# A change to a kernel

A Trainium2 kernel in Tile. Each change is traced through the code before it is run; then its result is given, and at the end why.

## The inputs

The reference program's inputs, by name, type and shape:

~~~text
L0_attn_hidden_states: float32 [8, 256, 128]
L0_attn_Wq: float32 [256, 128]
L0_attn_Wk: float32 [256, 128]
L0_attn_Wv: float32 [1024, 128]
L0_attn_Wo: float32 [128, 1024]
L0_attn_g_weight: float32 [64]
L0_ffn_gate_w: float32 [2, 128]
L0_ffn_w1: float32 [2, 128, 512]
L0_ffn_b1: float32 [2, 512]
L0_ffn_w2: float32 [2, 512, 128]
L0_ffn_b2: float32 [2, 128]
L0_ffn_sw1: float32 [128, 512]
L0_ffn_sb1: float32 [512]
L0_ffn_sw2: float32 [512, 128]
L0_ffn_sb2: float32 [128]
L1_attn_W_qkv: float32 [128, 384]
L1_attn_W_o: float32 [128, 128]
L1_ffn_Wg: float32 [8, 128]
L1_ffn_W1: float32 [8, 256, 128]
L1_ffn_W2: float32 [8, 256, 128]
L1_ffn_W3: float32 [8, 128, 256]
~~~

## The kernel

This version passes the check below. Parts that the changes do not touch are left out, as marked.

~~~python
import math
from contextlib import ExitStack
import numpy as np
import concourse.bass as bass
import concourse.tile as tile
from concourse import mybir
from concourse.masks import make_identity
# ... lines 8 to 13 stand in the diff
P = 128
B, T, D = 8, 256, 128
NT = B * T // P
TG = 4
NG = NT // TG
GW = TG * P
NH = 16
FD = 16
HD = 64
DH = 8
# ... lines 24 to 35 stand in the diff
    theta = np.float32(1.0) / np.float32(10000.0) ** freqs
    ang = np.arange(T, dtype=np.float32)[:, None] * theta[None, :]
    p = np.arange(P)
    c = np.zeros((P, C_END), np.float32)
    c[:, C_COS : C_COS + T] = np.cos(ang)[:, p % half].T
    sign = np.where(p % DH < half, -1.0, 1.0).astype(np.float32)
    c[:, C_SIN : C_SIN + T] = np.sin(ang)[:, p % half].T * sign[:, None]
    for j in range(2):
        c[:, C_M2 + j] = (p // FD) % 2 == j
    for j in range(4):
# ... lines 46 to 59 stand in the diff
    small,
    b2,
    w1,
    w2,
# ... lines 64 to 90 stand in the diff
        t = xpool.tile([P, TG, D], F32, tag="x", name=f"x0_{g}")
        nc.sync.dma_start(
# ... lines 93 to 106 stand in the diff
    b2_sb = load(b2, D, "b2", nc.gpsimd)
# ... lines 108 to 116 stand in the diff
    nc.vector.tensor_copy(ident_bf, ident)
    def blocks(name, inside, outside, lower):
        t = wpool.tile([P, SC], F32, tag="at", name=name)
        nc.gpsimd.memset(t, inside)
        for c in (0, 256):
            nc.gpsimd.affine_select(
                out=t[:, c : c + P],
                in_=t[:, c : c + P],
                compare_op=ALU.is_ge,
                fill=outside,
                base=0,
                pattern=[[-1 if lower else 1, P]],
# ... lines 129 to 143 stand in the diff
        return t
    eps_ln = column("eps_ln", LN_EPS)
    eps_rms = column("eps_rms", RMS_EPS)
    rt_half = column("rt_half", math.sqrt(0.5))
    wo_sb = cpool.tile([P, 8, D], F32, tag="wo", name="wo_sb")
    nc.vector.tensor_scalar_mul(
        wo_sb.rearrange("p c d -> p (c d)"), wo_raw, sml[:, S_G : S_G + 1]
    )
    ones3 = cpool.tile([3, P], F32, tag="ones3", name="ones3")
    nc.gpsimd.memset(ones3, 1.0)
    bsum = cpool.tile([P, D], F32, tag="bsum", name="bsum")
    pb = bank("pb")
    nc.tensor.matmul(pb[:, :D], ones3, b2_sb, start=True, stop=True)
    nc.vector.tensor_copy(bsum, pb[:, :D])
    def transposed(src, name, eng):
        pt = bank(f"pt_{name}")
        for t in range(TG):
            nc.tensor.transpose(pt[:, t * P : (t + 1) * P], src[:, t, :], ident)
        dst = gpool.tile([P, GW], F32, tag="xT", name=f"xT_{name}")
        if eng is nc.scalar:
            nc.scalar.copy(dst, pt)
# ... lines 165 to 171 stand in the diff
            nc.vector.bn_stats(st, r[:, t, :])
            nc.vector.bn_aggr(mv[:, t, :], st)
        sd = spool.tile([P, TG], F32, tag="sd", name=f"sd_{name}")
# ... lines 175 to 181 stand in the diff
                r[:, t, :],
                mv[:, t, 0:1],
                rs[:, t : t + 1],
                ALU.subtract,
                ALU.mult,
# ... lines 187 to 321 stand in the diff
        for t in range(TG):
            nc.tensor.matmul(
                pg[:, 2 * t : 2 * t + 2],
                xT[:, t * P : (t + 1) * P],
                sml[:, S_GW : S_GW + 2],
                start=True,
                stop=True,
            )
        sc = spool.tile([P, TG, 2], F32, tag="sc", name=f"sc_{g}")
# ... lines 331 to 342 stand in the diff
            e = (2, 0, 1)[n]
            h[e] = hpool.tile([P, 4, GW], F32, tag="hid", name=f"h_{g}_{e}")
            for c in range(4):
                k = 4 * e + c
                ph = ps_s.tile([P, GW], F32, tag="s", name=f"ph_{g}_{k}")
                nc.tensor.matmul(
                    ph, w1_sb[:, k * P : (k + 1) * P], src, start=True, stop=True
                )
                bias = sml[:, S_B1 + k : S_B1 + k + 1]
                if c % 2 == 0:
                    nc.scalar.activation(h[e][:, c, :], ph, AF.Relu, bias=bias)
# ... lines 354 to 357 left out
        po = ps_a.tile([P, TG, D], F32, tag="a", name=f"pf_{g}")
# ... lines 359 to 371 left out
    def attention1():
        nmx, mTs, prs, aug, ysb, state, rs = {}, {}, {}, {}, {}, {}, {}
        maxima = [
            lpool.tile([P, 2, P], F32, tag=f"mx{i}", name=f"mx{i}", bufs=1) for i in range(2)
# ... lines 376 to 383 left out
        rows = [slice(32 * i, 32 * i + 32) for i in range(4)]
        def pairs(name):
            return [
                ps_q.tile([P, 2, 512], F32, tag="q", name=f"{name}_{h}") for h in range(2)
            ]
        def inputs(g):
            rot = {}
            qT = lpool.tile([P, GW], F32, tag="rq", name=f"rq_{g}")
            kr = lpool.tile([P, GW], F32, tag="rk", name=f"rk_{g}", bufs=1)
            kT = gpool.tile([P, 4, GW], F32, tag="kT", name=f"kr_{g}")
            state[g] = qT, kT, vaug[g % 2]
            def turn():
                rot["x"] = transposed(xs[g], f"b{g}", nc.scalar)
            def rotated(n, part):
                w, tab = ((wqkv_sb, C_COS), (wsw_sb, C_SIN))[part]
                pq = bank(f"pr_{g}_{n}_{part}")
# ... lines 400 to 402 left out
                t = lpool.tile([P, 2, T], F32, tag="part", name=f"part_{g}_{n}{part}", bufs=3)
# ... lines 404 to 422 left out
            def values():
                pv = bank(f"pw_{g}")
                for t in range(TG):
                    nc.tensor.matmul(
                        pv[:, t * P : (t + 1) * P],
                        rot["x"][:, t * P : (t + 1) * P],
                        wqkv_sb[:, 2 * P : 3 * P],
                        start=True,
                        stop=True,
                    )
                nc.scalar.copy(
                    vaug[g % 2][:, :, :, 0:DH].rearrange("p t h d -> p (t h) d"),
                    pv.rearrange("p (n d) -> p n d", d=DH),
                )
# ... lines 437 to 488 left out
        def weights(b, part):
# ... lines 490 to 507 left out
            pr = hpool.tile([P, 4, 512], F32, tag="hid", name=f"pr_{b}{part}")
            for h in range(2):
# ... lines 510 to 512 left out
                nc.gpsimd.affine_select(
# ... lines 514 to 517 left out
                    base=0,
                    pattern=[[0, 2 * n], [1, P]],
                    channel_multiplier=-1,
# ... lines 521 to 542 left out
        def turned(b, q):
            pt = bank(f"pyt_{b}{q}")
# ... lines 545 to 558 left out
        def ended(b):
            g, s = b // 2, b % 2
            y = aug.pop(b)
            pt = bank(f"pyu_{b}")
            for q in range(2):
                nc.tensor.transpose(pt[:, q * P : (q + 1) * P], y[:, q, :], ident)
            yT = lpool.tile([P, T], F32, tag="y1T", name=f"y1T_{b}")
            nc.scalar.copy(yT, pt[:, :T])
            po = bank(f"pz_{b}")
            for q in range(2):
                nc.tensor.matmul(
                    po[:, q * P : (q + 1) * P],
                    yT[:, q * P : (q + 1) * P],
# ... lines 572 to 575 left out
            if s == 0:
                rs[g] = gpool.tile([P, TG, D], F32, tag="r", name=f"r2_{g}")
            nc.vector.tensor_add(
                rs[g][:, 2 * s : 2 * s + 2, :],
                po[:, : 2 * P].rearrange("p (q d) -> p q d", q=2),
# ... lines 581 to 588 stand in the diff
        def more(n=1):
            for _ in range(n):
                if work:
                    f, *a = work.pop(0)
                    f(*a)
        for b in range(-1, B + 2):
            a_, w_, e_, z_ = b + 1 < B and b + 1 >= 0, 0 <= b < B, 0 <= b - 1 < B, 0 <= b - 2 < B
            if b >= 0 and b % 2 == 0 and b // 2 + 1 < NG:
                work += inputs(b // 2 + 1)
# ... lines 598 to 625 left out
    def gates(g, x3):
        xT = transposed(x3, f"g{g}", nc.vector)
# ... lines 628 to 638 left out
        shape = [P, TG, E, E]
        other = s.unsqueeze(2).broadcast_to(shape)
        own = s.unsqueeze(3).broadcast_to(shape)
        gt = spool.tile(shape, F32, tag="gt", name=f"gt_{g}", bufs=2)
# ... lines 643 to 652 left out
        rank = spool.tile([P, TG, E], F32, tag="rank", name=f"rank_{g}")
        nc.vector.tensor_reduce(rank, gt, AX.X, ALU.add)
        top = spool.tile([P, TG, 1], F32, tag="top", name=f"top_{g}")
        nc.vector.tensor_reduce(top, s, AX.X, ALU.max)
        nc.vector.tensor_sub(s, s, top.broadcast_to([P, TG, E]))
        ex = spool.tile([P, TG, E], F32, tag="ex", name=f"ex_{g}")
        nc.scalar.activation(ex, s, AF.Exp)
        num = spool.tile([P, TG, E], F32, tag="num", name=f"num_{g}")
        nc.vector.scalar_tensor_tensor(num, rank, 2.0, ex, ALU.is_lt, ALU.mult)
        den = spool.tile([P, TG, 1], F32, tag="gden", name=f"gden_{g}")
        nc.vector.tensor_reduce(den, num, AX.X, ALU.add)
        rec = spool.tile([P, TG, 1], F32, tag="grec", name=f"grec_{g}")
# ... lines 665 to 671 stand in the diff
        for e in range(E):
            h = hpool.tile([P, 2, GW], F32, tag="hid", name=f"hh_{g}_{e}")
# ... lines 674 to 682 stand in the diff
                nc.vector.tensor_mul(h[:, c, :], ph[:, 1, :], sl)
            po = bank(f"pu_{g}_{e}")
            for t in range(TG):
                for c in range(2):
                    fc = 2 * e + c
# ... lines 688 to 694 stand in the diff
            for t in range(TG):
                nc.vector.scalar_tensor_tensor(
                    r[:, t, :],
                    po[:, t * P : (t + 1) * P],
                    gate[:, t, e : e + 1],
                    x3[:, t, :] if e == 0 else r[:, t, :],
                    ALU.mult,
                    ALU.add,
                )
        y = layernorm(r, f"o{g}")
# ... lines 705 to 717 stand in the diff
        tc.tile_pool(name="ps_a", bufs=1, space=bass.MemoryType.PSUM) as ps_a,
        tc.tile_pool(name="ps_m", bufs=1, space=bass.MemoryType.PSUM) as ps_m,
        tc.manual_schedule(engines={mybir.EngineType.PE}),
    ):
        attention1()
# ... lines 723 to 732 stand in the diff
    "small",
    "b2",
    "w1",
    "w2",
# ... lines 737 to 744 stand in the diff
def laid_out(i):
    def chunks(w, n):
        return w.reshape(n, P, -1).transpose(1, 0, 2).reshape(P, -1)
    w1 = np.concatenate([i["L0_ffn_w1"], i["L0_ffn_sw1"][None]])
    w2 = np.concatenate([i["L0_ffn_w2"], i["L0_ffn_sw2"][None]])
    b1 = np.concatenate([i["L0_ffn_b1"], i["L0_ffn_sb1"][None]])
    qkv = i["L1_attn_W_qkv"]
# ... lines 752 to 759 stand in the diff
                i["L1_ffn_Wg"].T,
                b1.reshape(12, P).T,
                np.tile(i["L0_attn_g_weight"], 2)[:, None],
            ],
            1,
        ),
        "b2": np.concatenate([i["L0_ffn_b2"], i["L0_ffn_sb2"][None]]),
        "w1": w1.transpose(1, 0, 2).reshape(P, -1),
        "w2": chunks(w2.reshape(12 * P, D), 12),
# ... lines 769 to 776 stand in the diff
def kernel(**inputs):
    import concourse.bacc as bacc
    from concourse.bass_utils import run_bass_kernel_spmd
    given = laid_out({k: np.asarray(v) for k, v in inputs.items()})
    nc = bacc.Bacc("TRN2", target_bir_lowering=False, num_devices=1)
    arrays, args = {}, []
    for name in _ORDER:
        a = np.ascontiguousarray(given[name])
        arrays[f"in_{name}"] = a
        args.append(
            nc.dram_tensor(
# ... lines 788 to 790 left out
    args.append(nc.dram_tensor("out_0", (B * T, D), F32, kind="ExternalOutput").ap())
# ... lines 792 to 795 left out
~~~

## The check

Each version is built for the chip and then run in the instruction-level simulator with its race detector on. The run must end, and the outputs must be finite and agree with the reference within bounds. A version can fail by a data race, a semaphore race, a deadlock, NaN or inf, wrong values, a read of memory that it has not written, or a refusal by the build. The simulator fills memory that was never written with NaN and refuses most reads of bytes that still belong to an earlier tile. Tile gives a tile its slot at its first write; tiles of one tag take their slots in the order in which the code first writes them, while other ready work may be reordered; a deadlock over slots is found when the kernel is built. The race detector takes semaphore waits and drains, with what follows from them, as order. Queue order serves between TensorE's matmuls and transposes, except in the row-tile case below; on another engine it does not order a compute instruction's write after an earlier compute instruction's read, whatever the distance. It also counts as data races, when nothing orders them, two engines on one PSUM bank and 32-partition quadrant, reads included; two matmuls from different row tiles of one tiling mode into one bank and quadrant; and two Pool instructions in which different Q7 cores both read or both write the same 16 partitions, the cores being counted from each operand's start partition. A wait on an engine's compute instruction covers its earlier compute instructions. Most reads of SBUF or PSUM bytes last written under another tensor's name are refused, padding included.

## Change 1, to the kernel above

~~~diff
--- before.py
+++ after.py
@@ -8,6 +8,7 @@
 from concourse._compat import with_exitstack
 F32 = mybir.dt.float32
 BF16 = mybir.dt.bfloat16
+I32 = mybir.dt.int32
 AF = mybir.ActivationFunctionType
 ALU = mybir.AluOpType
 AX = mybir.AxisListType
@@ -24,12 +25,17 @@
 HID = 512
 E, F = 8, 256
 NFC = E * F // P
+SG = NG - 1
+ST = SG * TG
+SN = 2 * ST + E - 1
+SW = D + 4
 SC = 3 * P
 NEG = -1e30
 LN_EPS = 1e-5
 RMS_EPS = 1e-5
+HEADS = [8 * f + 2 * i + j for f in range(2) for j in range(2) for i in range(4)]
 S_GW, S_WG, S_B1, S_G = 0, 2, 10, 22
-C_COS, C_SIN, C_M2, C_M4, C_TRI, C_PICK, C_END = 0, 256, 512, 514, 518, 582, 1094
+C_COS, C_SIN, C_M2, C_M4, C_TRI, C_TWO, C_SEL, C_PICK, C_FULL, C_TILE, C_DEST, C_END = 0, 256, 512, 514, 518, 582, 614, 742, 1254, 1266, 1297, 1321
 def shape_constants():
     half = DH // 2
     freqs = np.arange(half, dtype=np.float32) / np.float32(half)
@@ -46,14 +52,22 @@
         c[:, C_M4 + j] = (p // DH) % 4 == j
     e = np.arange(E)
     c[:, C_TRI : C_TRI + E * E] = (e[None, :] < e[:, None]).reshape(1, -1)
+    for j in range(2):
+        c[j * HD : (j + 1) * HD, C_TWO + j] = 1.0
+        c[p % 32 == j, C_SEL + j * HD : C_SEL + (j + 1) * HD] = 1.0
     for j in range(4):
         c[p % 32 == j, C_PICK + j * P : C_PICK + (j + 1) * P] = 1.0
+    c[:, C_FULL : C_FULL + ST] = P * np.arange(ST)
+    c[:, C_TILE : C_TILE + SN] = np.arange(SN)
+    tr = np.arange(2 * ST)
+    c[:, C_DEST : C_DEST + 2 * ST] = 2 * ((tr // 2)[None, :] * P + p[:, None]) + tr % 2
     return c
 @with_exitstack
 def network(
     ctx: ExitStack,
     tc: tile.TileContext,
     x,
+    xt,
     wqk,
     wv,
     wo,
@@ -64,27 +78,28 @@
     wqkv,
     wsw,
     wo1,
-    e1,
-    e2,
+    e12,
     e3,
     consts,
     out,
 ):
     nc = tc.nc
     early = ExitStack()
+    dram = ctx.enter_context(tc.tile_pool(name="dram", bufs=1, space=bass.MemoryType.DRAM))
     cpool = ctx.enter_context(tc.tile_pool(name="const", bufs=1))
     xpool = ctx.enter_context(tc.tile_pool(name="x", bufs=8))
     gpool = ctx.enter_context(tc.tile_pool(name="group", bufs=2))
     hpool = ctx.enter_context(tc.tile_pool(name="hidden", bufs=4))
-    wpool = ctx.enter_context(tc.tile_pool(name="work", bufs=3))
     spool = ctx.enter_context(tc.tile_pool(name="stat", bufs=4))
-    ps_s = early.enter_context(tc.tile_pool(name="ps_s", bufs=2, space=bass.MemoryType.PSUM))
-    ps_a = early.enter_context(tc.tile_pool(name="ps_a", bufs=1, space=bass.MemoryType.PSUM))
+    layer0 = ExitStack()
+    wpool = layer0.enter_context(tc.tile_pool(name="work", bufs=3))
+    lpool = layer0.enter_context(tc.tile_pool(name="layer0", bufs=2))
+    ps_a = early.enter_context(tc.tile_pool(name="ps_a", bufs=2, space=bass.MemoryType.PSUM))
     ps_m = early.enter_context(tc.tile_pool(name="ps_m", bufs=2, space=bass.MemoryType.PSUM))
     def bank(name):
         return ps_m.tile([P, 512], F32, tag="m", name=name)
-    def load(src, cols, name, eng):
-        t = cpool.tile([src.shape[0], cols], F32, tag=name, name=name)
+    def load(src, cols, name, eng, pool=cpool):
+        t = pool.tile([src.shape[0], cols], F32, tag=name, name=name)
         eng.dma_start(t, src)
         return t
     def load_x(g):
@@ -93,14 +108,20 @@
             t, x[g * GW : (g + 1) * GW, :].rearrange("(t p) d -> p t d", p=P)
         )
         return t
-    xs = {0: load_x(0)}
+    def load_xt(g):
+        t = lpool.tile([P, GW], F32, tag="xt", name=f"xt_{g}", bufs=NG)
+        nc.sync.dma_start(t, xt[:, g * GW : (g + 1) * GW])
+        return t
+    xts = {0: load_xt(0)}
     wqk_sb = load(wqk, 512, "wqk", nc.scalar)
     cst = load(consts, C_END, "cst", nc.gpsimd)
     wv_sb = load(wv, 1024, "wv", nc.scalar)
     sml = load(small, 23, "sml", nc.gpsimd)
     wo_raw = hpool.tile([P, 8 * D], F32, tag="hid", name="wo_raw")
     nc.scalar.dma_start(wo_raw, wo)
+    xs = {0: load_x(0)}
     for g in range(1, NG):
+        xts[g] = load_xt(g)
         xs[g] = load_x(g)
     w1_sb = load(w1, 3 * HID, "w1", nc.sync)
     w2_sb = load(w2, 3 * HID, "w2", nc.sync)
@@ -108,9 +129,6 @@
     wqkv_sb = load(wqkv, 3 * D, "wqkv", nc.gpsimd)
     wsw_sb = load(wsw, 2 * D, "wsw", nc.gpsimd)
     wo1_sb = load(wo1, D, "wo1", nc.gpsimd)
-    e1_sb = load(e1, E * F, "e1", nc.sync)
-    e2_sb = load(e2, E * F, "e2", nc.sync)
-    e3_sb = load(e3, E * F, "e3", nc.sync)
     ident = cpool.tile([P, P], F32, tag="ident", name="ident")
     make_identity(nc, ident)
     ident_bf = cpool.tile([P, P], BF16, tag="ident_bf", name="ident_bf")
@@ -129,15 +147,37 @@
                 channel_multiplier=1 if lower else -1,
             )
         return t
-    causal = cpool.tile([P, 2, SC], F32, tag="causal", name="causal")
+    causal = cpool.tile([P, 2 * P], F32, tag="causal", name="causal")
     c1 = blocks("c1", 1.0, 0.0, False)
     for a in range(2):
-        nc.vector.tensor_copy(causal[:, a, :], c1)
+        nc.vector.tensor_copy(causal[:, a * P : (a + 1) * P], c1[:, 0:P])
     neg = blocks("neg", 0.0, NEG, True)
     mask = cpool.tile([P, 4 * P], BF16, tag="mask", name="mask")
     for j in range(4):
         nc.vector.tensor_copy(mask[:, j * P : (j + 1) * P], neg[:, 0:P])
     pick = cst[:, C_PICK : C_PICK + 4 * P].rearrange("p (j k) -> p j k", j=4)
+    before = cpool.tile([P, P], BF16, tag="before", name="before")
+    nc.gpsimd.memset(before, 1.0)
+    nc.gpsimd.affine_select(
+        out=before,
+        in_=before,
+        compare_op=ALU.is_ge,
+        fill=0.0,
+        base=-1,
+        pattern=[[1, P]],
+        channel_multiplier=-1,
+    )
+    ones_bf = cpool.tile([P, P], BF16, tag="ones_bf", name="ones_bf")
+    nc.gpsimd.memset(ones_bf, 1.0)
+    slots = dram.tile([SN * P, SW], F32, tag="slots", name="slots")
+    answers = dram.tile([2 * ST * P, D], F32, tag="answers", name="answers")
+    empty = cpool.tile([P, SW], F32, tag="empty", name="empty")
+    nc.gpsimd.memset(empty, 0.0)
+    nc.gpsimd.memset(empty[:, D + 1 : D + 2], 1e6)
+    fill = nc.sync.dma_start(
+        slots.rearrange("(t p) w -> p t w", p=P),
+        empty.unsqueeze(1).broadcast_to([P, SN, SW]),
+    )
     def column(name, value):
         t = cpool.tile([P, 1], F32, tag=name, name=name)
         nc.gpsimd.memset(t, value)
@@ -165,7 +205,7 @@
         else:
             nc.vector.tensor_copy(dst, pt)
         return dst
-    def layernorm(r, name):
+    def layernorm(r, name, y=None):
         mv = spool.tile([P, TG, 2], F32, tag="mv", name=f"mv_{name}")
         for t in range(TG):
             st = spool.tile([P, 6], F32, tag="bn", name=f"bn_{name}_{t}")
@@ -175,7 +215,8 @@
         nc.scalar.activation(sd, mv[:, :, 1], AF.Sqrt, bias=eps_ln)
         rs = spool.tile([P, TG], F32, tag="rs", name=f"rs_{name}")
         nc.vector.reciprocal(rs, sd)
-        y = xpool.tile([P, TG, D], F32, tag="x", name=f"x_{name}")
+        if y is None:
+            y = xpool.tile([P, TG, D], F32, tag="x", name=f"x_{name}")
         for t in range(TG):
             nc.vector.tensor_scalar(
                 y[:, t, :],
@@ -187,135 +228,218 @@
             )
         return y
     SQ_SCALE = 0.25 * math.sqrt(0.5)
-    def attention0_inputs(g):
-        xT = transposed(xs[g], f"a{g}", nc.scalar)
-        qT = lpool.tile([P, 2, GW], F32, tag="qT", name=f"qT_{g}")
-        kT = gpool.tile([P, 4, GW], F32, tag="kT", name=f"kT_{g}")
-        for f in range(2):
-            pq = bank(f"pq_{g}_{f}")
-            nc.tensor.matmul(
-                pq, wqk_sb[:, f * P : (f + 1) * P], xT, start=True, stop=True
-            )
-            nc.scalar.copy(qT[:, f, :], pq)
-            pk = bank(f"pk_{g}_{f}")
-            nc.tensor.matmul(
-                pk, wqk_sb[:, (2 + f) * P : (3 + f) * P], xT, start=True, stop=True
-            )
-            for j in range(2):
-                nc.vector.tensor_scalar_mul(
-                    kT[:, 2 * f + j, :], pk, cst[:, C_M2 + j : C_M2 + j + 1]
-                )
-        v = []
-        for t in range(TG):
-            if t % 2 == 0:
-                v.append(hpool.tile([P, 2, NH * HD], F32, tag="hid", name=f"v_{g}_{t}"))
+    def attention0():
+        two = cst[:, C_TWO : C_TWO + 32]
+        sel = cst[:, C_SEL : C_SEL + P]
+        xsum = spool.tile([P, B], F32, tag="xsum", name="xsum", bufs=1)
+        vsum = spool.tile([P, 8, B], F32, tag="vsum", name="vsum", bufs=1)
+        rsT = [
+            lpool.tile([P, 512], F32, tag=f"rsT{i}", name=f"rsT{i}", bufs=1) for i in range(2)
+        ]
+        for t in rsT:
+            nc.gpsimd.memset(t, 0.0)
+        qTs, kTs, vs, ys, y2s, ats, pys, rs0 = {}, {}, {}, {}, {}, {}, {}, {}
+        def project(g):
+            xT = xts[g]
+            qTs[g] = lpool.tile([P, 2, GW], F32, tag="qT", name=f"qT_{g}")
+            kTs[g] = gpool.tile([P, 4, GW], F32, tag="kT", name=f"kT_{g}")
+            vs[g] = [
+                hpool.tile([P, 2, NH * HD], F32, tag="hid", name=f"v_{g}_{s}") for s in range(2)
+            ]
+            def queries(f):
+                pq = bank(f"pq_{g}_{f}")
+                nc.tensor.matmul(
+                    pq, wqk_sb[:, f * P : (f + 1) * P], xT, start=True, stop=True
+                )
+                nc.scalar.copy(qTs[g][:, f, :], pq)
+            def keys(f):
+                pk = bank(f"pk_{g}_{f}")
+                nc.tensor.matmul(
+                    pk, wqk_sb[:, (2 + f) * P : (3 + f) * P], xT, start=True, stop=True
+                )
+                for j in range(2):
+                    nc.vector.tensor_scalar_mul(
+                        kTs[g][:, 2 * f + j, :], pk, cst[:, C_M2 + j : C_M2 + j + 1]
+                    )
+            def values(t, hf):
+                pv = bank(f"pv_{g}_{t}_{hf}")
+                w = slice(hf * 512, (hf + 1) * 512)
+                nc.tensor.matmul(
+                    pv, xT[:, t * P : (t + 1) * P], wv_sb[:, w], start=True, stop=True
+                )
+                nc.scalar.copy(vs[g][t // 2][:, t % 2, w], pv)
+            out = []
             for hf in range(2):
-                pv = bank(f"pv_{g}_{t}_{hf}")
-                nc.tensor.matmul(
-                    pv,
-                    xT[:, t * P : (t + 1) * P],
-                    wv_sb[:, hf * 512 : (hf + 1) * 512],
+                out += [(queries, hf), (keys, hf), (values, 0, hf), (values, 1, hf)]
+            out += [(values, t, hf) for hf in range(2) for t in (2, 3)]
+            return out
+        def sums():
+            for g in range(NG):
+                nc.vector.tensor_reduce(
+                    xsum[:, 2 * g : 2 * g + 2],
+                    xts[g].rearrange("p (s q t) -> p s q t", q=2, t=P)[:, :, 0, :],
+                    AX.X,
+                    ALU.add,
+                )
+            pc = bank("pc")
+            for c in range(8):
+                nc.tensor.matmul(
+                    pc[:, c * B : (c + 1) * B],
+                    wv_sb[:, c * P : (c + 1) * P],
+                    xsum,
                     start=True,
                     stop=True,
                 )
-                nc.scalar.copy(v[-1][:, t % 2, hf * 512 : (hf + 1) * 512], pv)
-        return qT, kT, v
-    def attention0_scores(g, s, f, j, ip, qT, kT):
-        ps = ps_s.tile([P, 2, 512], F32, tag="s", name=f"s_{g}{s}{f}{j}{ip}")
-        c = s * T
-        for a in range(2):
-            r = slice(32 * (2 * ip + a), 32 * (2 * ip + a) + 32)
-            nc.tensor.matmul(
-                ps[:, a, 0:256],
-                kT[r, 2 * f + j, c : c + P],
-                qT[r, f, c : c + T],
-                start=True,
-                stop=True,
-            )
-            nc.tensor.matmul(
-                ps[:, a, 256:384],
-                kT[r, 2 * f + j, c + P : c + T],
-                qT[r, f, c + P : c + T],
-                start=True,
-                stop=True,
-            )
-        sq = lpool.tile([P, 2, SC], F32, tag="sq", name=f"sq_{g}{s}{f}{j}{ip}")
-        nc.scalar.activation(sq, ps[:, :, :SC], AF.Square, bias=rt_half, scale=SQ_SCALE)
-        at = wpool.tile([P, 2, SC], F32, tag="at", name=f"at_{g}{s}{f}{j}{ip}")
-        nc.vector.scalar_tensor_tensor(at, sq, 0.5, causal, ALU.add, ALU.mult)
-        return at
-    def attend(ps, at, a, vals, col, width):
-        o = slice(col, col + width)
-        nc.tensor.matmul(ps[:, 0, o], at[:, a, 0:P], vals(0), start=True, stop=True)
-        nc.tensor.matmul(ps[:, 1, o], at[:, a, P : 2 * P], vals(0), start=True, stop=False)
-        nc.tensor.matmul(ps[:, 1, o], at[:, a, 2 * P : SC], vals(1), start=False, stop=True)
-    def attention0_half(g, s, f, qT, kT, v):
-        py = ps_a.tile([P, 2, 512], F32, tag="a", name=f"py_{g}{s}{f}")
-        steps = [(j, ip) for j in range(2) for ip in range(2)]
-        ahead = attention0_scores(g, s, f, *steps[0], qT, kT)
-        for n, (j, ip) in enumerate(steps):
-            at = ahead
-            if n + 1 < len(steps):
-                ahead = attention0_scores(g, s, f, *steps[n + 1], qT, kT)
-            for a in range(2):
-                hh = 2 * (2 * ip + a) + j
-                h = 8 * f + hh
-                attend(
-                    py,
-                    at,
-                    a,
-                    lambda m, h=h: v[s][:, m, h * HD : (h + 1) * HD],
-                    hh * HD,
-                    HD,
-                )
-        y = lpool.tile([P, 2, 512], F32, tag="y", name=f"y_{g}{s}{f}")
-        nc.scalar.copy(y, py)
-        y2 = lpool.tile([P, 2, 512], F32, tag="y2", name=f"y2_{g}{s}{f}")
-        nc.gpsimd.tensor_mul(y2, y, y)
-        ss = spool.tile([P, 16], F32, tag="ss", name=f"ss_{g}{s}{f}")
-        nc.vector.tensor_reduce(
-            ss, y2.rearrange("p q (h e) -> p (q h) e", e=HD), AX.X, ALU.add
-        )
-        sd = spool.tile([P, 16], F32, tag="sdr", name=f"sdr_{g}{s}{f}")
-        nc.scalar.activation(sd, ss, AF.Sqrt, bias=eps_rms, scale=1.0 / HD)
-        rs = spool.tile([P, 16], F32, tag="rsr", name=f"rsr_{g}{s}{f}")
-        nc.vector.reciprocal(rs, sd)
-        yn = lpool.tile([P, 2, 512], F32, tag="yn", name=f"yn_{g}{s}{f}")
-        nc.vector.tensor_mul(
-            yn.rearrange("p q (h e) -> p (q h) e", e=HD),
-            y.rearrange("p q (h e) -> p (q h) e", e=HD),
-            rs.unsqueeze(2).broadcast_to([P, 16, HD]),
-        )
-        yT = lpool.tile([P, 2, 512], F32, tag="yT", name=f"yT_{g}{s}{f}", bufs=3)
-        for q in range(2):
-            pt = bank(f"pyt_{g}{s}{f}{q}")
-            for c in range(4):
-                nc.tensor.transpose(
-                    pt[:, c * P : (c + 1) * P], yn[:, q, c * P : (c + 1) * P], ident
-                )
-            nc.scalar.copy(yT[:, q, :], pt)
-        return yT
-    def attention0(g):
-        qT, kT, v = attention0_inputs(g)
-        r = gpool.tile([P, TG, D], F32, tag="r", name=f"r0_{g}")
-        for s in range(2):
-            yT = [attention0_half(g, s, f, qT, kT, v) for f in range(2)]
-            po = bank(f"po_{g}{s}")
-            for q in range(2):
-                for c in range(8):
-                    nc.tensor.matmul(
-                        po[:, q * P : (q + 1) * P],
-                        yT[c // 4][:, q, (c % 4) * P : (c % 4 + 1) * P],
-                        wo_sb[:, c, :],
-                        start=(c == 0),
-                        stop=(c == 7),
-                    )
+            nc.vector.tensor_scalar_mul(
+                vsum.rearrange("p c b -> p (c b)"), pc[:, : 8 * B], 0.5
+            )
+        def scores(n):
+            b, f, j = n // 4, n // 2 % 2, n % 2
+            g, c = b // 2, (b % 2) * T
+            qT, kT = qTs[g], kTs[g]
+            ps = ps_q.tile([P, 4, 512], F32, tag="q", name=f"s_{n}")
+            rows = [slice(32 * i, 32 * i + 32) for i in range(4)]
+            for i, r in enumerate(rows):
+                nc.tensor.matmul(
+                    ps[:, i, 0:SC].rearrange("p (a q) -> p a q", q=P)[:, 0::2, :],
+                    kT[r, 2 * f + j, c : c + P],
+                    qT[r, f, c : c + T].rearrange("p (a q) -> p a q", q=P),
+                    start=True,
+                    stop=True,
+                )
+            for i, r in enumerate(rows):
+                nc.tensor.matmul(
+                    ps[:, i, P : 2 * P],
+                    kT[r, 2 * f + j, c + P : c + T],
+                    qT[r, f, c + P : c + T],
+                    start=True,
+                    stop=True,
+                )
+            at = wpool.tile([P, 4, SC], F32, tag="at", name=f"at_{n}")
+            nc.scalar.activation(at, ps[:, :, 0:SC], AF.Square, bias=rt_half, scale=SQ_SCALE)
+            nc.vector.scalar_tensor_tensor(
+                at[:, :, 0 : 2 * P],
+                at[:, :, 0 : 2 * P],
+                0.5,
+                causal.unsqueeze(1).broadcast_to([P, 4, 2 * P]),
+                ALU.add,
+                ALU.mult,
+            )
+            ats[n] = at
+        def attend0(n):
+            b, s = n // 4, n % 4
+            at, v = ats.pop(n), vs[b // 2][b % 2]
+            py = ps_a.tile([P, 2, 2, P], F32, tag="a", name=f"py_{n}")
+            for cc in range(2):
+                for part in range(2):
+                    for hh in range(2):
+                        i = 2 * cc + hh
+                        o = slice(HD * hh, HD * hh + HD)
+                        w = slice((4 * s + i) * HD, (4 * s + i + 1) * HD)
+                        if part == 0:
+                            nc.tensor.matmul(
+                                py[o, cc],
+                                v[:, 0, w],
+                                at[:, i, :].rearrange("p (a q) -> p a q", q=P)[:, 0::2, :],
+                                start=True,
+                                stop=False,
+                            )
+                        else:
+                            nc.tensor.matmul(
+                                py[o, cc, 1],
+                                v[:, 1, w],
+                                at[:, i, P : 2 * P],
+                                start=False,
+                                stop=True,
+                            )
+            y = lpool.tile([P, 2, 2, P], F32, tag="y", name=f"y_{n}", bufs=9)
+            nc.scalar.copy(y[:, :, 0, :], py[:, :, 0, :])
             nc.vector.tensor_add(
-                r[:, 2 * s : 2 * s + 2, :],
-                po[:, : 2 * P].rearrange("p (q d) -> p q d", q=2),
-                xs[g][:, 2 * s : 2 * s + 2, :],
-            )
-        return layernorm(r, f"a{g}")
+                y[:, :, 1, :],
+                py[:, :, 1, :],
+                vsum[:, 2 * s : 2 * s + 2, b : b + 1].broadcast_to([P, 2, P]),
+            )
+            y2 = lpool.tile([P, 512], F32, tag="y2", name=f"y2_{n}", bufs=4)
+            yf = y.rearrange("p c q t -> p (c q t)")
+            nc.gpsimd.tensor_mul(y2, yf, yf)
+            ys[n], y2s[n] = yf, y2
+        def norms(b):
+            pm = bank(f"pss_{b}")
+            for s in range(4):
+                nc.tensor.matmul(
+                    pm[32 * s : 32 * s + 32, :], two, y2s.pop(4 * b + s), start=True, stop=True
+                )
+            st = lpool.tile([P, 512], F32, tag="st", name=f"st_{b}", bufs=1)
+            nc.vector.transpose(st, pm)
+            sd = spool.tile([P, 16, 2], F32, tag="sdr", name=f"sdr_{b}")
+            nc.scalar.activation(
+                sd,
+                st.rearrange("p (k r) -> p k r", r=32)[:, :, 0:2],
+                AF.Sqrt,
+                bias=eps_rms,
+                scale=1.0 / HD,
+            )
+            rt = rsT[b % 2]
+            nc.vector.reciprocal(rt.rearrange("p (k r) -> p k r", r=32)[:, :, 0:2], sd)
+            rs = lpool.tile([P, 512], F32, tag="rs", name=f"rs_{b}", bufs=1)
+            nc.vector.transpose(rs, rt)
+            rs0[b] = rs
+        def scaled(b, s):
+            pb = bank(f"pbc_{b}{s}")
+            r = slice(32 * s, 32 * s + 32)
+            nc.tensor.matmul(pb, sel[r, :], rs0[b][r, :], start=True, stop=True)
+            yn = ys.pop(4 * b + s)
+            nc.vector.tensor_mul(yn, yn, pb)
+            ys[b, s] = yn.rearrange("p (c t) -> p c t", c=2)
+        def outputs(b, q):
+            g, t = b // 2, 2 * (b % 2) + q
+            if q == 0:
+                pys[b] = bank(f"po_{b}")
+            po = pys[b][:, q * P : (q + 1) * P]
+            for c in range(8):
+                nc.tensor.matmul(
+                    po,
+                    ys[b, c // 2][:, c % 2, q * P : (q + 1) * P],
+                    wo_sb[:, c, :],
+                    start=(c == 0),
+                    stop=(c == 7),
+                )
+            if t == 0:
+                rs0["r", g] = gpool.tile([P, TG, D], F32, tag="r", name=f"r0_{g}")
+            r = rs0["r", g]
+            nc.vector.tensor_add(r[:, t, :], po, xs[g][:, t, :])
+            if t == TG - 1:
+                xs[g] = layernorm(r, f"a{g}")
+        n_steps = 4 * B
+        work = project(0)
+        for f, *a in work[:4]:
+            f(*a)
+        sums()
+        work = work[4:]
+        for n in range(n_steps + 8):
+            if n < n_steps:
+                if n % 8 == 2 and n // 8 + 1 < NG:
+                    work += project(n // 8 + 1)
+                scores(n)
+            if 1 <= n <= n_steps:
+                attend0(n - 1)
+            for _ in range(2):
+                if work:
+                    f, *a = work.pop(0)
+                    f(*a)
+            b, k = (n - 5) // 4, (n - 5) % 4
+            if 0 <= b < B:
+                if k == 0:
+                    norms(b)
+                if k == 1:
+                    scaled(b, 0)
+                    scaled(b, 1)
+                if k == 2:
+                    scaled(b, 2)
+                    scaled(b, 3)
+                    outputs(b, 0)
+                if k == 3:
+                    outputs(b, 1)
     def ffn0(g, x1):
         xT = transposed(x1, f"f{g}", nc.vector)
         pg = bank(f"pg_{g}")
@@ -331,12 +455,12 @@
         nc.vector.tensor_copy(sc.rearrange("p t e -> p (t e)"), pg[:, : 2 * TG])
         first = spool.tile([P, TG, 1], F32, tag="first", name=f"first_{g}")
         nc.vector.tensor_tensor(first, sc[:, :, 0:1], sc[:, :, 1:2], ALU.is_ge)
-        xm = gpool.tile([P, TG, D], F32, tag="xm", name=f"xm_{g}", bufs=1)
+        xm = midpool.tile([P, TG, D], F32, tag="xm", name=f"xm_{g}", bufs=1)
         nc.vector.tensor_mul(xm, x1, first.broadcast_to([P, TG, D]))
         x0T = transposed(xm, f"m{g}", nc.scalar)
-        x1T = gpool.tile([P, GW], F32, tag="x1T", name=f"x1T_{g}", bufs=1)
+        x1T = midpool.tile([P, GW], F32, tag="x1T", name=f"x1T_{g}", bufs=1)
         nc.gpsimd.tensor_sub(x1T, xT, x0T)
-        res = gpool.tile([P, TG, D], F32, tag="res", name=f"res_{g}")
+        res = midpool.tile([P, TG, D], F32, tag="res", name=f"res_{g}")
         nc.gpsimd.tensor_add(res, x1, bsum.unsqueeze(1).broadcast_to([P, TG, D]))
         h = [None] * 3
         for n, src in enumerate((xT, x0T, x1T)):
@@ -581,8 +705,18 @@
                 xs[g][:, 2 * s : 2 * s + 2, :],
             )
             if s == 1:
-                xs[g] = layernorm(rs[g], f"b{g}")
+                if g < SG:
+                    pays[g] = [
+                        route.tile([P, TG, SW], F32, tag=f"pay{g}{r}", name=f"pay{g}{r}")
+                        for r in range(2)
+                    ]
+                    xs[g] = layernorm(rs[g], f"b{g}", pays[g][0][:, :, 0:D])
+                    nc.scalar.copy(pays[g][1][:, :, 0:D], xs[g])
+                else:
+                    xs[g] = layernorm(rs[g], f"b{g}")
                 gate[g] = gates(g, xs[g])
+                if g == SG - 1:
+                    gate["nets"] = routed(chosen, ranked, pays)
         for f, *a in inputs(0):
             f(*a)
         work = []
@@ -665,7 +799,228 @@
         nc.vector.reciprocal(rec, den)
         gate = cpool.tile([P, TG, E], F32, tag=f"gate{g}", name=f"gate_{g}")
         nc.vector.tensor_mul(gate, num, rec.broadcast_to([P, TG, E]))
+        if g < SG:
+            ts = slice(g * TG, (g + 1) * TG)
+            nc.vector.tensor_single_scalar(chosen[:, ts, :], rank, 2.0, op=ALU.is_lt)
+            for n in range(2):
+                nc.vector.tensor_single_scalar(
+                    ranked[:, ts, n, :], rank, float(n), op=ALU.is_equal
+                )
+            w = spool.tile([P, TG, 2, E], F32, tag="gw", name=f"gw_{g}")
+            nc.vector.tensor_mul(
+                w, ranked[:, ts], gate.unsqueeze(2).broadcast_to([P, TG, 2, E])
+            )
+            for n in range(2):
+                meta = pays[g][n]
+                nc.vector.tensor_reduce(meta[:, :, D : D + 1], w[:, :, n, :], AX.X, ALU.add)
+                nc.vector.tensor_copy(
+                    meta[:, :, D + 1],
+                    cst[:, C_DEST + 2 * g * TG + n : C_DEST + 2 * (g + 1) * TG : 2],
+                )
         return gate
+    def routed(chosen, ranked, pays):
+        n = ST
+        pc = bank("pc1")
+        pcv = pc[:, : E * (n + 1)].rearrange("p (t e) -> p t e", e=E)
+        nc.tensor.matmul(
+            pc[:, : E * (n + 1)],
+            before,
+            chosen.rearrange("p t e -> p (t e)"),
+            start=True,
+            stop=False,
+        )
+        for t in range(n):
+            nc.tensor.matmul(
+                pcv[:, t + 1 :, :],
+                ones_bf,
+                chosen[:, t : t + 1, :].broadcast_to([P, n - t, E]),
+                start=False,
+                stop=(t == n - 1),
+            )
+        cnt = spool.tile([P, n + 1, E], F32, tag="cnt", name="cnt", bufs=1)
+        nc.vector.tensor_copy(cnt, pcv)
+        q = spool.tile([P, E, n], F32, tag="cq", name="cq", bufs=1)
+        nc.vector.tensor_tensor(
+            q,
+            cnt[:, n, :].unsqueeze(2).broadcast_to([P, E, n]),
+            cst[:, C_FULL : C_FULL + n].unsqueeze(1).broadcast_to([P, E, n]),
+            ALU.is_gt,
+        )
+        tiles = spool.tile([P, E], F32, tag="tiles", name="tiles", bufs=1)
+        nc.vector.tensor_reduce(tiles, q, AX.X, ALU.add)
+        w = spool.tile([P, E, E], F32, tag="cw", name="cw", bufs=1)
+        nc.vector.tensor_tensor(
+            w,
+            tiles.unsqueeze(1).broadcast_to([P, E, E]),
+            cst[:, C_TRI : C_TRI + E * E].rearrange("p (a b) -> p a b", a=E),
+            ALU.mult,
+        )
+        base = spool.tile([P, E], F32, tag="base", name="base", bufs=1)
+        nc.vector.tensor_reduce(base, w, AX.X, ALU.add)
+        place = spool.tile([P, n, E], F32, tag="place", name="place", bufs=1)
+        nc.vector.scalar_tensor_tensor(
+            place,
+            base.unsqueeze(1).broadcast_to([P, n, E]),
+            float(P),
+            cnt[:, 0:n, :],
+            ALU.mult,
+            ALU.add,
+        )
+        pick2 = spool.tile([P, n, 2, E], F32, tag="pick2", name="pick2", bufs=1)
+        nc.vector.tensor_tensor(
+            pick2, ranked, place.unsqueeze(2).broadcast_to([P, n, 2, E]), ALU.mult
+        )
+        slot = spool.tile([P, n, 2], F32, tag="slot", name="slot", bufs=1)
+        nc.vector.tensor_reduce(slot, pick2, AX.X, ALU.add)
+        slot_i = spool.tile([P, n, 2], I32, tag="slot_i", name="slot_i", bufs=1)
+        nc.vector.tensor_copy(slot_i, slot)
+        nc.vector.tensor_add(base, base, tiles)
+        u = spool.tile([P, SN, E], F32, tag="cu", name="cu", bufs=1)
+        nc.vector.tensor_tensor(
+            u,
+            base.unsqueeze(1).broadcast_to([P, SN, E]),
+            cst[:, C_TILE : C_TILE + SN].unsqueeze(2).broadcast_to([P, SN, E]),
+            ALU.is_le,
+        )
+        nets = spool.tile([P, SN], F32, tag="nets", name="nets", bufs=1)
+        nc.vector.tensor_reduce(nets, u, AX.X, ALU.add)
+        nets_i = spool.tile([P, SN], I32, tag="nets_i", name="nets_i", bufs=1)
+        nc.vector.tensor_scalar_min(nets_i, nets, float(E - 1))
+        scatters = []
+        for t in range(n):
+            for r in range(2):
+                i = nc.gpsimd.indirect_dma_start(
+                    out=slots,
+                    out_offset=bass.IndirectOffsetOnAxis(ap=slot_i[:, t, r : r + 1], axis=0),
+                    in_=pays[t // TG][r][:, t % TG, :],
+                    in_offset=None,
+                )
+                apart(i, "slots")
+        return nets_i
+    def apart(i, group):
+        tc.declare_no_dep(i.ins, group=group, reason="each row is written once")
+        tc.add_to_no_dep_group(group, i.ins)
+    def networks(nets_i):
+        xg, xT, h, hT, di = {}, {}, {}, {}, {}
+        n_chunks = -(-SN // TG)
+        n_pairs = -(-SN // 2)
+        net = {}
+        def fetch(c):
+            k = min(TG, SN - c * TG)
+            xg[c] = lpool.tile([P, TG, SW], F32, tag="xg", name=f"xg_{c}", bufs=4)
+            nc.sync.dma_start(
+                xg[c][:, :k, :],
+                slots[c * GW : c * GW + k * P, :].rearrange("(t p) w -> p t w", p=P),
+            )
+            di[c] = spool.tile([P, TG], I32, tag="di", name=f"di_{c}")
+            nc.gpsimd.tensor_copy(di[c][:, :k], xg[c][:, :k, D + 1])
+        def turn_in(c):
+            k = min(TG, SN - c * TG)
+            pt = bank(f"px_{c}")
+            for t in range(k):
+                nc.tensor.transpose(pt[:, t * P : (t + 1) * P], xg[c][:, t, 0:D], ident)
+            xT[c] = gpool.tile([P, GW], F32, tag="xT", name=f"xTs_{c}")
+            nc.vector.tensor_copy(xT[c][:, : k * P], pt[:, : k * P])
+        def up(m):
+            ph = ps_s.tile([P, 2, 512], F32, tag="s", name=f"pg_{m}")
+            k = min(2, SN - 2 * m)
+            for a in range(k):
+                i = 2 * m + a
+                net[i] = nc.values_load(
+                    nets_i[0:1, i : i + 1],
+                    engines=[mybir.EngineType.PE],
+                    min_val=0,
+                    max_val=E - 1,
+                    skip_runtime_bounds_check_because="a count of at most 8, and no more than 7",
+                )
+                nc.tensor.matmul(
+                    ph[:, a, :],
+                    xT[i // TG][:, (i % TG) * P : (i % TG + 1) * P],
+                    e12_sb[:, bass.ds(net[i], 1), :].rearrange("p e f -> p (e f)"),
+                    start=True,
+                    stop=True,
+                )
+            sl = lpool.tile([P, 2, F], F32, tag="sl", name=f"sg_{m}")
+            nc.scalar.activation(sl[:, :k], ph[:, :k, 0:F], AF.Silu)
+            h[m] = lpool.tile([P, 2, F], F32, tag="hg", name=f"hg_{m}")
+            nc.vector.tensor_mul(h[m][:, :k], ph[:, :k, F : 2 * F], sl[:, :k])
+        def turn(m):
+            k = min(2, SN - 2 * m)
+            pt = bank(f"ph_{m}")
+            for a in range(k):
+                for c in range(2):
+                    w = slice((2 * a + c) * P, (2 * a + c + 1) * P)
+                    nc.tensor.transpose(pt[:, w], h[m][:, a, c * P : (c + 1) * P], ident)
+            hT[m] = lpool.tile([P, 4, P], F32, tag="hT", name=f"hT_{m}")
+            nc.scalar.copy(
+                hT[m][:, : 2 * k].rearrange("p a q -> p (a q)"), pt[:, : 2 * k * P]
+            )
+        def down(m):
+            k = min(2, SN - 2 * m)
+            po = bank(f"pd_{m}")
+            yg = lpool.tile([P, 2, D], F32, tag="yg", name=f"yg_{m}", bufs=4)
+            for a in range(k):
+                i = 2 * m + a
+                for c in range(2):
+                    nc.tensor.matmul(
+                        po[:, a * P : (a + 1) * P],
+                        hT[m][:, 2 * a + c, :],
+                        e3_sb[:, bass.ds(net[i], 1), c * D : (c + 1) * D].rearrange(
+                            "p e d -> p (e d)"
+                        ),
+                        start=(c == 0),
+                        stop=(c == 1),
+                    )
+            for a in range(k):
+                i = 2 * m + a
+                c, t = i // TG, i % TG
+                gt = xg[c][:, t, D : D + 1]
+                if a == 0:
+                    nc.vector.tensor_scalar_mul(yg[:, a, :], po[:, a * P : (a + 1) * P], gt)
+                else:
+                    nc.scalar.activation(
+                        yg[:, a, :], po[:, a * P : (a + 1) * P], AF.Copy, scale=gt
+                    )
+                j = nc.gpsimd.indirect_dma_start(
+                    out=answers,
+                    out_offset=bass.IndirectOffsetOnAxis(ap=di[c][:, t : t + 1], axis=0),
+                    in_=yg[:, a, :],
+                    in_offset=None,
+                    bounds_check=2 * ST * P - 1,
+                    oob_is_err=False,
+                )
+                apart(j, "answers")
+        for c in range(min(3, n_chunks)):
+            fetch(c)
+        turn_in(0)
+        for m in range(n_pairs + 2):
+            if m < n_pairs:
+                up(m)
+            if m % 2 == 0:
+                c = m // 2
+                if c + 3 < n_chunks:
+                    fetch(c + 3)
+                if c + 1 < n_chunks:
+                    turn_in(c + 1)
+            if 0 <= m - 1 < n_pairs:
+                turn(m - 1)
+            if m - 2 >= 0:
+                down(m - 2)
+    def joined(g, x3):
+        yb = lpool.tile([P, TG, 2, D], F32, tag="yb", name=f"yb_{g}")
+        nc.sync.dma_start(
+            yb,
+            answers[2 * g * GW : 2 * (g + 1) * GW, :].rearrange(
+                "(t p r) d -> p t r d", t=TG, r=2
+            ),
+        )
+        r = gpool.tile([P, TG, D], F32, tag="r", name=f"r3_{g}")
+        nc.gpsimd.tensor_add(r, x3, yb[:, :, 0, :])
+        nc.vector.tensor_add(r, r, yb[:, :, 1, :])
+        y = layernorm(r, f"o{g}")
+        nc.sync.dma_start(
+            out[g * GW : (g + 1) * GW, :].rearrange("(t p) d -> p t d", p=P), y
+        )
     def ffn1(g, x3, gate):
         xT = transposed(x3, f"h{g}", nc.vector)
         r = gpool.tile([P, TG, D], F32, tag="r", name=f"r3_{g}")
@@ -674,9 +1029,10 @@
             for c in range(2):
                 fc = 2 * e + c
                 ph = ps_s.tile([P, 2, 512], F32, tag="s", name=f"pp_{g}_{fc}")
-                for n, w in enumerate((e1_sb, e2_sb)):
+                for n in range(2):
+                    w = n * F + c * P
                     nc.tensor.matmul(
-                        ph[:, n, :], w[:, fc * P : (fc + 1) * P], xT, start=True, stop=True
+                        ph[:, n, :], e12_sb[:, e, w : w + P], xT, start=True, stop=True
                     )
                 sl = lpool.tile([P, GW], F32, tag="sl", name=f"sl_{g}_{fc}")
                 nc.scalar.activation(sl, ph[:, 0, :], AF.Silu)
@@ -688,7 +1044,7 @@
                     nc.tensor.matmul(
                         po[:, t * P : (t + 1) * P],
                         h[:, c, t * P : (t + 1) * P],
-                        e3_sb[:, fc * P : (fc + 1) * P],
+                        e3_sb[:, e, c * D : (c + 1) * D],
                         start=(c == 0),
                         stop=(c == 1),
                     )
@@ -705,13 +1061,24 @@
         nc.sync.dma_start(
             out[g * GW : (g + 1) * GW, :].rearrange("(t p) d -> p t d", p=P), y
         )
-    with tc.tile_pool(name="layer0", bufs=2) as lpool:
+    with (
+        layer0,
+        tc.tile_pool(name="ps_q", bufs=1, space=bass.MemoryType.PSUM) as ps_q,
+        tc.manual_schedule(engines={mybir.EngineType.PE}),
+    ):
+        attention0()
+    ps_s = early.enter_context(tc.tile_pool(name="ps_s", bufs=2, space=bass.MemoryType.PSUM))
+    with tc.tile_pool(name="mid", bufs=2) as midpool:
         for g in range(NG):
-            xs[g] = attention0(g)
-    for g in range(NG):
-        xs[g] = ffn0(g, xs[g])
+            xs[g] = ffn0(g, xs[g])
     early.close()
-    gate = {}
+    gate, pays = {}, {}
+    route = ctx.enter_context(tc.tile_pool(name="route", bufs=1))
+    e12_sb = load(e12, 2 * E * F, "e12", nc.sync, route).rearrange("p (e f) -> p e f", e=E)
+    e3_sb = load(e3, E * F, "e3", nc.sync, route).rearrange("p (e d) -> p e d", e=E)
+    chosen = route.tile([P, ST + 1, E], BF16, tag="chosen", name="chosen")
+    nc.gpsimd.memset(chosen[:, ST, :], 0.0)
+    ranked = route.tile([P, ST, 2, E], F32, tag="ranked", name="ranked")
     with (
         tc.tile_pool(name="layer1", bufs=2) as lpool,
         tc.tile_pool(name="ps_q", bufs=3, space=bass.MemoryType.PSUM) as ps_q,
@@ -723,10 +1090,15 @@
     lpool = ctx.enter_context(tc.tile_pool(name="layer2", bufs=2))
     ps_s = ctx.enter_context(tc.tile_pool(name="ps_s", bufs=2, space=bass.MemoryType.PSUM))
     ps_m = ctx.enter_context(tc.tile_pool(name="ps_m", bufs=3, space=bass.MemoryType.PSUM))
-    for g in range(NG):
-        ffn1(g, xs[g], gate[g])
+    with tc.manual_schedule(engines={mybir.EngineType.PE}):
+        networks(gate["nets"])
+        for g in range(SG, NG):
+            ffn1(g, xs[g], gate[g])
+    for g in range(SG):
+        joined(g, xs[g])
 _ORDER = [
     "x",
+    "xt",
     "wqk",
     "wv",
     "wo",
@@ -737,8 +1109,7 @@
     "wqkv",
     "wsw",
     "wo1",
-    "e1",
-    "e2",
+    "e12",
     "e3",
     "consts",
 ]
@@ -752,8 +1123,9 @@
     return {
         "x": i["L0_attn_hidden_states"].reshape(B * T, D),
         "wqk": np.concatenate([i["L0_attn_Wq"].T, i["L0_attn_Wk"].T], 1),
-        "wv": i["L0_attn_Wv"].T,
-        "wo": chunks(i["L0_attn_Wo"].T, 8),
+        "xt": i["L0_attn_hidden_states"].reshape(B * T, D).T,
+        "wv": i["L0_attn_Wv"].reshape(NH, HD, D)[HEADS].reshape(NH * HD, D).T,
+        "wo": chunks(i["L0_attn_Wo"].T.reshape(NH, HD, D)[HEADS].reshape(NH * HD, D), 8),
         "small": np.concatenate(
             [
                 i["L0_ffn_gate_w"].T,
@@ -769,8 +1141,7 @@
         "wqkv": qkv,
         "wsw": qkv[:, : 2 * D].reshape(D, 2 * NH, 2, DH // 2)[:, :, ::-1].reshape(D, 2 * D),
         "wo1": i["L1_attn_W_o"].reshape(4, 4, DH, D).transpose(1, 0, 2, 3).reshape(D, D),
-        "e1": i["L1_ffn_W1"].reshape(E * F, D).T,
-        "e2": i["L1_ffn_W2"].reshape(E * F, D).T,
+        "e12": np.concatenate([i["L1_ffn_W1"], i["L1_ffn_W2"]], 1).reshape(2 * E * F, D).T,
         "e3": chunks(i["L1_ffn_W3"].transpose(0, 2, 1).reshape(E * F, D), NFC),
         "consts": shape_constants(),
     }
~~~

### Trace

1. Hunks in order.
- `I32`, `SG=3`, `ST=12`, `SN=31`, `SW=132`, `HEADS`; `cst` grows to 1321 columns.
- New input `xt`, merged `e12`; DRAM pool; `wpool` and `lpool` under `layer0`; `ps_a` bufs 2; tag `xt` bufs 4.
- `causal` [P,256]; new `before`, `ones_bf`, `empty`, DRAM `slots` [3968,132], `answers` [3072,128]; DMA `fill`.
- `layernorm` accepts a destination.
- `attention0` rewritten: `ps_q` [P,4,512], `py`, tags `y` (9), `y2` (4), `st`, `rs`, `rsT`.
- `xm`, `x1T`, `res` move to `midpool`.
- `ended` allocates `pay{g}{r}` [P,4,132] and calls `routed`.
- `gates` writes `chosen`, `ranked`, pay metadata; new `routed` and `networks` with indirect DMAs, and `joined`.
- `ffn1` reindexed; pools reordered; `route` pool; host layouts.

2. Constants. 582+32=614, 614+128=742, 742+512=1254, +12=1266, +31=1297, +24=1321, each equal to the next offset. The `C_DEST` slice for g=2, n=1 is 1314:1321:2, four elements, inside the tile.

3. PSUM totals. Layer 0: `ps_a` 2 tiles of 2 KiB, `ps_m` 2, `ps_q` 4 banks: 8 of 8. `ffn0`: `ps_q` is closed, then `ps_s` 2 × [P,512] with 2+2 gives 6. Layer 2: 2×2+3=7. The `ps_q` shapes of layer 1 do not change.

4. SBUF in layer 0, KiB per partition: const about 37, x 16, group 24 (xT 4, kT 16, r 4), hidden 32, work 18, layer0 50 (xt 8, rsT 4, qT 8, y 18, y2 8, st 2, rs 2), stat about 13. About 190 against about 208, so it fits. For layer 1 the total cannot be formed; `route` (about 38) replaces e1–e3 (24), work (9) and the mid tags (8).

5. Row tiles in `scores`. Row tile i writes only `ps[:, i, ...]`, bank i, in both loops, so no two row tiles meet in a bank. Columns 0:128 and 256:384 come from the first loop, 128:256 from the second, so `ps[:, :, 0:SC]` is fully written before the Square. In `scaled` each row tile s has its own `pbc` tile. `norms` and `attend0` use column tiles.

6. Written-bits in `py`. The Trainium skill page "PSUM — Partial Sum Buffer" states that a first matmul clears the bits of the bank on the quadrants it writes. For cc=0, hh=0 starts on partitions 0:64 and hh=1 on 64:128, disjoint quadrants; part 1 then adds onto `py[o, 0, 1]`. The starts of cc=1 come after cc=0 is complete, and the data stay. `py` is read by ScalarE and VectorE in one bank of one tile, a pair Tile serializes; the same holds for `po` in `down`.

7. Values of `attention0`. Block 2 of `at` (k0×q1) gets no +0.5; `vsum` = 0.5·Σv over the first 128 tokens supplies it. Step s=2f+j, position 4s+i, maps by `HEADS` to head 8f+2i+j, the old `h`. `vsum` chunk 2s+cc has partitions hh·64, as `y` does. `pm` row 32s+j holds the sum of squares of half j; after two block transposes `rs` row 32s+j holds the reciprocal, and `sel` spreads it over 64 partitions. The other columns of `rsT` are the memset zeros. The algebra agrees.

8. Slots under the fixed PE order.
- `y`: at n=4b+8, `attend0(4b+7)` precedes `outputs(b,1)`; live are 4b..4b+7, 8 of 9.
- `y2`: at n=5 `y2_4` needs the slot of `y2_0`, freed by the first matmul of `norms(0)`, which needs only `y2_0`, written earlier on GpSimd. Only the GpSimd write stalls.
- `hid`: group 2's `v` is first written from n=10, group 0's last read is `attend0(7)` at n=8.
- `m`: `po_1` is held from n=11 to n=12 while two `values` banks rotate through the other slot, each freed by a ScalarE copy.
- `xg` bufs 4: `fetch(4)` at m=2 needs `xg_0`, last read in `down(1)` at m=3; `turn_in(4)` comes at m=6, so only the DMA stalls.
None of these forms a cycle.

9. Routing indices. `cnt[:, t]` is earlier partitions of tile t plus all tiles before t; `chosen[:, 12]` is memset, so `cnt[:, 12]` is the total. 3072 picks need at most 24+7=31 tiles, so `slot_i` < 3968. Empty rows carry destination 1e6 and are dropped by `bounds_check=3071`. Each row of `answers` is written once, provided the left-out tie-break gives distinct ranks.

10. Who writes each `pay` tile before its first read? Each row has 132 columns.
- 0:128: `layernorm(rs[g], ..., pays[g][0][:, :, 0:D])` and `nc.scalar.copy(pays[g][1][:, :, 0:D], xs[g])`.
- 128: `tensor_reduce(meta[:, :, D : D + 1], ...)`.
- 129: `tensor_copy(meta[:, :, D + 1], ...)`.
- 130 and 131: no line. `empty` gets a full memset, but it is a different tile; `pays` is a new name, so the left-out old lines do not touch it.
The read is `in_=pays[t // TG][r][:, t % TG, :]`, the whole row of 528 bytes. At t=0, r=0 it reads bytes 520..527 of every partition of `pay00`, never written under that name; at t=11, r=1 bytes 2104..2111 of `pay21`. All 24 scatters do this.

11. What those bytes hold. `route` opens after `layer0` and `mid` have closed. It holds e12 16 KiB, e3 8 KiB, small tiles and six pays of 2112 bytes, about 38 KiB, against 68 KiB released. If it takes that space, the two columns were last written as `at`, `xt`, `y` or similar, and the check refuses such a read, padding included. If it took fresh space, the bytes were never written, also a listed failure. No output value depends on these columns, so the fault is the read itself. It occurs on every schedule, in `ended` of group 2.

12. Remaining places. `apart` removes order only within the groups `slots` and `answers`, whose rows are distinct; `fill` is in neither group and stays ordered before the scatters. `fetch` and `joined` read what the grouped DMAs write, both after the read of step 10. `fetch(7)` has k=3, and `turn_in`, `up(15)` and `down(15)` limit themselves to `:k`. New GpSimd operands are all SBUF or DRAM and start at partition 0. Each new VectorE instruction has at most one PSUM input. The broadcast source of `fill` is allowed by the Trainium skill page "DMA: Bandwidth & Descriptors", which says a source may repeat. On 31 `values_load` registers and register-offset moving operands the Trainium skill does not say.

13. Weighing. No refusal by the build follows from printed lines, though the register use of step 12 leaves one possible. Layer 0 and `ffn0` trace clean. The first certain fault is the scatter reading columns 130:132 of the `pay` tiles, ahead of any possible race on `slots` or `answers`. The run is expected to stop at the first scatter in `routed` with a read of memory not written under that tile.

Verdict before the run: it reads memory that it has not written, or goes out of bounds (chance of passing: 17 in 100).

### Result

The version read memory that it had not written, or went out of bounds.

~~~text
RuntimeError: Attempt to read data for sbuf tensor pay00_2912 (id: 347) accessed memory that's potentially conflicting with
  - xt_1_98 (line 112, id: 13)
~~~

## Trying a fix

Steps 10 and 11 found it: `pay00` in the message is the `in_` tile of the first scatter, and `xt_1`, made at line 112 in the closed `layer0`, last held bytes in its padding columns 130 and 131. `SW = D + 4` creates them; nothing uses them.

~~~diff
--- before.py
+++ after.py
@@ -29,5 +29,5 @@
 ST = SG * TG
 SN = 2 * ST + E - 1
-SW = D + 4
+SW = D + 2
 SC = 3 * P
 NEG = -1e30
~~~

Every row now has 130 columns, all written: 128 of data, the weight at 128, the destination at 129. `pay`, `empty`, `slots` and `xg` take their width from `SW`, so they agree, and rows are 520 bytes. Space shrinks. No instruction or ordering changes. What remains is a fault hidden behind the first scatter: a race on `slots` or `answers`, or the register-offset matmuls, so passing is somewhat more likely than not. Chance of passing: 66 in 100.

The patched version passed the check.

The run confirms that the unwritten padding was the fault and that no second one lay behind it for the check; the patched version was not run on a chip. The patch cures the fault, since the scatters no longer read a column without a writer. It adds no order and gives up only the two unused columns. A memset of columns 130:132 in each `pay` tile would be another place to mend.

## Why change 1 failed

The rule comes from the check, padding included: most reads of SBUF or PSUM bytes last written under another tensor's name are refused. Before the change there were no `pay` tiles and no whole-row scatter, so no padding was read.

Only the checker objects. By the code, the two columns travel to `slots` and `xg`, where compute reads only `0:D`, `D : D + 1` and `D + 1`, so no output depends on them; the failing version was not run on a chip.

The trace in hindsight. Step 10 decided it, by listing the writers of each `pay` column against the full-row read; step 11 placed `route` over released space, which the message confirms.

Step 4's "const about 37" is about 1 KiB high: the tiles add to about 36 KiB per partition, so its listed parts sum to about 176 plus stat; the fit stands. The "about 38" for `route` in steps 4 and 11 is high too: its tiles add to about 37 KiB, and it still fits the released space.

Step 8 is false in three details. Group 2's `v` is first written at n=11, because the work list gives `queries` and `keys` at n=10. While `po_1` is held, from n=11 to n=12, the work list runs `queries` and `keys` and not two `values`, so one bank is freed by a ScalarE copy and the other by VectorE multiplies. For `fetch(4)` the GpSimd copy into `di_4` waits too, not only the DMA. None of these makes a cycle.

Step 9 rested on the left-out tie-break, and step 3 and step 4 on left-out layer 1 lines. The run settles that the build accepts the space and the 31 `values_load` registers. The patched version keeps `apart` and the register-offset matmuls, so those doubts close for the simulator only.

To carry over. When a DMA or an instruction reads a tile, list the writer of every column that it reads under that tile's name, padding included; most reads of an unwritten column fail the check, in fresh space or over released space, even if no result uses it.
